# A change to a kernel

A Trainium2 kernel in Tile. Each change is traced through the code before it is run; then its result is given, and at the end why.

## The inputs

From the reference program:

~~~python
kernel_name = 'mk_sandwich_d1_jaxref_r8_cf1b76'
~~~

The reference program's inputs, by name, type and shape:

~~~text
L0_attn_x: float32 [16, 256, 256]
L0_attn_W_Q: float32 [16, 256, 128]
L0_attn_W_K: float32 [16, 256, 128]
L0_attn_W_V: float32 [16, 256, 128]
L0_attn_W_O: float32 [16, 128, 256]
L0_attn_b_Q: float32 [16, 128]
L0_attn_b_K: float32 [16, 128]
L0_attn_b_V: float32 [16, 128]
L0_attn_b_O: float32 [256]
L0_ffn_gate_W_packed: int32 [2048, 128]
L0_ffn_gate_scales: float32 [2048, 8]
L0_ffn_up_W_packed: int32 [2048, 128]
L0_ffn_up_scales: float32 [2048, 8]
L0_ffn_down_W_packed: int32 [256, 1024]
L0_ffn_down_scales: float32 [256, 64]
~~~

## The kernel

This version passes the check below.

~~~python
import math
from collections import deque
from contextlib import ExitStack
import concourse.bass as bass
import concourse.tile as tile
from concourse import mybir
from concourse._compat import with_exitstack
from concourse.masks import make_identity
F32 = mybir.dt.float32
F32R = mybir.dt.float32r
I32 = mybir.dt.int32
BF16 = mybir.dt.bfloat16
AF = mybir.ActivationFunctionType
ALU = mybir.AluOpType
B, S, D, H, E, FF = 16, 256, 256, 16, 128, 2048
P = 128
NT = B * S
TB = 512
NBLK = NT // TB
NG = 8
BIG = 1.0e30
EPS = 1e-5
@with_exitstack
def kernel_body(
    ctx: ExitStack,
    tc: tile.TileContext,
    x: bass.AP,
    wq: bass.AP,
    wk: bass.AP,
    wv: bass.AP,
    wo: bass.AP,
    bq: bass.AP,
    bk: bass.AP,
    bv: bass.AP,
    bo: bass.AP,
    gp: bass.AP,
    gs: bass.AP,
    up: bass.AP,
    us: bass.AP,
    dp: bass.AP,
    ds: bass.AP,
    out: bass.AP,
):
    nc = tc.nc
    qscale = -1.0 / math.sqrt(E)
    const = ctx.enter_context(tc.tile_pool(name="const", bufs=1))
    wp = ctx.enter_context(tc.tile_pool(name="w", bufs=2))
    work = ctx.enter_context(tc.tile_pool(name="work", bufs=2))
    small = ctx.enter_context(tc.tile_pool(name="small", bufs=3))
    dram = ctx.enter_context(tc.tile_pool(name="dram", bufs=1, space=bass.MemoryType.DRAM))
    ps = ctx.enter_context(tc.tile_pool(name="ps", bufs=1, space=bass.MemoryType.PSUM))
    def f(ap):
        return ap.bitcast(F32)
    ident = const.tile([P, P], F32, name="ident")
    make_identity(nc, ident)
    mask = const.tile([P, 2 * P], F32, name="mask")
    nc.gpsimd.memset(mask, 0.0)
    nc.gpsimd.affine_select(
        out=mask[:, P:], in_=mask[:, P:], pattern=[[-1, P]],
        compare_op=ALU.is_ge, fill=BIG, base=0, channel_multiplier=1,
    )
    mhalf = const.tile([P, 4], F32, name="mhalf")
    nc.gpsimd.memset(mhalf, -0.5)
    bqk = const.tile([P, 3, H], F32, name="bqk")
    bqs = const.tile([P, H], F32, name="bqs")
    boT = const.tile([P, 2], F32, name="boT")
    x1d = dram.tile([NT, D], F32, name="x1d")
    XT = {}
    ready = set()
    queue = [None]
    def dma(dst, src):
        if queue[0] is None:
            queue[0] = nc.sync.dma_start(dst, src).ins
            return
        with tc.issue_after(queue[0]):
            queue[0] = nc.sync.dma_start(dst, src).ins
    last = {}
    def run(op, dst, *args, **kw):
        with ExitStack() as behind:
            for m in last.values():
                behind.enter_context(tc.issue_after(m))
            ins = op(dst, *args, **kw)
        last[ins.ins.engine] = ins.ins
        return ins
    V_, G_, A_, N_ = "vgan"
    urgent, behind, splits, idle, made = deque(), deque(), deque(), deque(), deque()
    now = [0]
    late = deque()
    def step(jobs, kinds=None):
        while jobs:
            job, at, kind = jobs[0]
            if kinds and (at > now[0] or kind not in kinds + N_):
                return False
            try:
                to = next(job)
                jobs[0][1:] = (now[0] + to[1], to[0]) if isinstance(to, tuple) else (now[0] + 1, to)
            except StopIteration:
                jobs.popleft()
            if not kinds or kind != N_:
                return True
        return False
    def add(jobs, job, kind):
        jobs.append([job, 0, kind])
    def overdue(time):
        while late and late[0][0] <= time:
            _, do, args = late.popleft()
            do(*args)
    def slot(kinds, *lanes):
        now[0] += 1
        overdue(now[0])
        for jobs in lanes or (splits, urgent, behind, made, idle):
            if step(jobs, kinds):
                return
    def finish(jobs):
        while jobs:
            step(jobs)
            overdue(now[0] + 4)
    def await_(found, key, jobs):
        while key not in found:
            step(jobs)
    def half(t, b, hf):
        r = b * TB + hf * S
        return t[r : r + S, :].rearrange("(t p) d -> p t d", p=P)
    def ln_stats(srcs):
        n = len(srcs)
        st = small.tile([P, 4, 6], F32, tag="st", name="st")
        mv = small.tile([P, 4, 2], F32, tag="mv", name="mv")
        rs = small.tile([P, 4], F32, tag="rs", name="rs")
        for t in range(n):
            run(nc.vector.bn_stats, st[:, t, :], srcs[t])
            if t % 2:
                yield V_
        for t in range(n):
            run(nc.vector.bn_aggr, mv[:, t, :], st[:, t, :])
        run(nc.vector.tensor_scalar, rs[:, :n], mv[:, :n, 1], EPS, None, ALU.add)
        yield G_
        run(nc.gpsimd.tensor_tensor, rs[:, :n], rs[:, :n], mhalf[:, :n], ALU.pow)
        return mv, rs
    def pairs_of_h(ap, out):
        return ap.rearrange("p (two h) -> p two h" if out else "p (h two) -> p two h", two=2)
    def ln_apply(dst, src, mv, rs, t):
        run(nc.gpsimd.tensor_scalar, dst, src, mv[:, t, 0:1], rs[:, t : t + 1], ALU.subtract, ALU.mult)
    def ln_shift(mv, rs, n):
        nb = small.tile([P, 4], F32, tag="nb", name="nb")
        run(nc.vector.scalar_tensor_tensor, nb[:, :n], mv[:, :n, 0], -1.0, rs[:, :n], ALU.mult, ALU.mult)
        return nb
    def ln_apply_act(dst, src, nb, rs, t):
        run(nc.scalar.activation, dst, src, AF.Identity, bias=nb[:, t : t + 1], scale=rs[:, t : t + 1])
    def x_load(src, b, hf, tag=None):
        if tag:
            xs = work.tile([P, 3, D], F32, tag=tag, name="xs")[:, 0:2]
        else:
            xs = work.tile([P, 2, D], F32, tag="xs", name="xs", bufs=4)
        dma(xs, half(src, b, hf))
        return xs
    def wide(name):
        return work.tile([P, 4, D], F32, tag="wide", name=name, bufs=4)
    def spread(hop, tr):
        to = hop.rearrange("(k j) a n -> a j k n", k=4)
        for a in range(4):
            dma(to[a], tr[32 * a : 32 * (a + 1)])
    def turn_tokens(hop, xn):
        tr = wide("xtr").rearrange("p a b -> p (a b)").rearrange("p (k m i) -> p k m i", k=4, m=8)
        for kt in range(2):
            run(
                nc.vector.transpose,
                tr[:, :, 4 * kt : 4 * kt + 4, :].rearrange("p k t i -> p t k i"),
                xn[:, :, kt * P : (kt + 1) * P].rearrange("p t (k j) -> p t k j", k=4),
            )
            yield (V_, 1) if kt == 0 else (N_, 2)
        spread(hop, tr.rearrange("p k m i -> p k (m i)"))
    def split_tokens(key, hop):
        xr = wide("xr")
        dma(xr, hop)
        yield A_, 8
        xr = xr.rearrange("p a (m i) -> p m a i", m=8)
        xt = work.tile([P, 2, 2, TB], F32R, tag="xT", name="xT", bufs=4)
        for kt in range(2):
            src = xr[:, 4 * kt : 4 * kt + 4]
            hi, lo = (xt[:, h, kt, :].rearrange("p (t a i) -> p t a i", t=4, a=4) for h in range(2))
            run(nc.scalar.copy, hi, src)
            run(nc.gpsimd.tensor_tensor, lo, src, f(hi), ALU.subtract)
            if kt == 0:
                yield A_
        XT[key] = xt
        ready.add(key)
    def ln1(b):
        xs = [x_load(x, b, hf) for hf in range(2)]
        yield V_, 7
        mv, rs = yield from ln_stats([xs[hf][:, t, :] for hf in range(2) for t in range(2)])
        xn = wide("xn")
        for t in range(4):
            yield G_
            ln_apply(xn[:, t, :], xs[t // 2][:, t % 2, :], mv, rs, t)
        yield V_
        hop = dram.tile([P, 4, 2 * P], F32, tag="xhop", name="xhop", bufs=2)
        yield from turn_tokens(hop, xn)
        yield N_, 5
        yield from split_tokens((1, b), hop)
    def first_tokens():
        xs = [x_load(x, 0, hf) for hf in range(2)]
        yield V_
        stats = []
        for hf in range(2):
            stats.append((yield from ln_stats([xs[hf][:, t, :] for t in range(2)])))
        w_split(0, "k")
        xn = wide("xn")
        nb = ln_shift(*stats[1], 2)
        for t in range(2):
            mv, rs = stats[0]
            run(
                nc.vector.tensor_scalar,
                xn[:, t, :], xs[0][:, t, :], mv[:, t, 0:1], rs[:, t : t + 1], ALU.subtract, ALU.mult,
            )
        for t in range(2):
            ln_apply_act(xn[:, 2 + t, :], xs[1][:, t, :], nb, stats[1][1], t)
        w_split(0, "q")
        xt = XT[1, 0] = work.tile([P, 2, 2, TB], F32R, tag="xT", name="xT", bufs=4)
        for hf in range(2):
            tp = ps.tile([P, 2, S], F32, tag=("pk", "pq")[hf], name="tpx")
            for kt in range(2):
                for t in range(2):
                    run(
                        nc.tensor.transpose,
                        tp[:, kt, t * P : (t + 1) * P], xn[:, 2 * hf + t, kt * P : (kt + 1) * P], ident,
                    )
            cols = slice(hf * S, (hf + 1) * S)
            hi, lo = xt[:, 0, :, cols], xt[:, 1, :, cols]
            run(nc.scalar.copy, hi, tp)
            run(nc.vector.tensor_tensor, lo, tp, f(hi), ALU.subtract)
        ready.add((1, 0))
    W = {}
    RAW = {}
    WD = {}
    def w_raw(g, n):
        src = {"q": wq, "k": wk, "v": wv, "o": wo}[n]
        raw = work.tile([P, 512], F32, tag="raw", name=f"raw{n}", bufs=6)
        dma(raw, src[g])
        RAW[g, n] = raw
    def w_tile(n):
        return wp.tile([P, 2, 1024 if n == "v" else 512], F32R, tag=f"w{n}", name=f"w{n}", bufs=2)
    def w_view(w):
        return w.rearrange("p s (k c) -> p s k c", k=2)
    HALF = {}
    def w_split(p, n):
        raw = RAW.pop((p, n)).rearrange("p (k c) -> p k c", k=2)
        key, done = p, True
        if n == "v":
            key, done = p // 2, p % 2
            w = HALF.pop(key) if done else w_tile(n)
            if not done:
                HALF[key] = w
            wv_ = w_view(w)[:, :, :, (p % 2) * 256 : (p % 2 + 1) * 256]
        else:
            w = w_tile(n)
            wv_ = w_view(w)
        c = qscale if n == "q" else 1.0
        run(nc.scalar.activation, wv_[:, 0], raw, AF.Copy, scale=c)
        if n in "vo":
            run(nc.gpsimd.tensor_tensor, wv_[:, 1], raw, f(wv_[:, 0]), ALU.subtract)
        else:
            run(nc.vector.scalar_tensor_tensor, wv_[:, 1], raw, c, f(wv_[:, 0]), ALU.mult, ALU.subtract)
        ahead = p + (2 if n == "v" else 1)
        if ahead < NG:
            w_raw(ahead, n)
        if done:
            W[key, n] = w_view(w)
            late.append((now[0] + 4, w_keep, (key, n, w)))
    def w_keep(key, n, w):
        WD[key, n] = dram.tile(list(w.shape), F32, name=f"w{n}{key}")
        dma(WD[key, n], f(w))
    def split(p, n):
        w_split(p, n)
        yield from ()
    def w_get(p, n):
        if p < NG:
            add(splits, split(p, n), A_ if n in "vo" else V_)
        elif p < len(pairs):
            overdue(now[0] + 4)
            if n == "v":
                key, part = p // 2, p % 2
                w = HALF.pop(key) if part else w_tile(n)
                HALF[key] = w
                dma(f(w[:, part]), WD[key % (NG // 2), n][:, part])
                if part:
                    W[key, n] = w_view(HALF.pop(key))
            else:
                w = w_tile(n)
                dma(f(w), WD[p % NG, n])
                W[p, n] = w_view(w)
    MOVING_LAST = ((0, 0), (1, 0), (0, 1))
    STATIONARY_LAST = ((0, 0), (0, 1), (1, 0))
    def mm3(o, terms, passes=STATIONARY_LAST, start=True, stop=True, shared=False):
        todo = [(lhs(a), rhs(c)) for lhs, rhs in terms for a, c in passes]
        for i, (lhs, rhs) in enumerate(todo):
            run(
                nc.tensor.matmul, o, lhs, rhs, start=start and i == 0, stop=stop and i == len(todo) - 1, skip_group_check=shared
            )
    units = [(b, g, j) for b in range(NBLK) for g in range(NG) for j in range(2)]
    N = len(units)
    pairs = [(b, g) for b in range(NBLK) for g in range(NG)]
    Q, K, V, PR, TR, HOP, PT, PH, Z, PO = {}, {}, {}, {}, {}, {}, {}, {}, {}, {}
    after = deque()
    def st_qk(i):
        b, g, j = units[i]
        h = 2 * g + j
        await_(ready, (1, b), urgent)
        await_(W, (i // 2, "k"), splits)
        await_(W, (i // 2, "q"), splits)
        xt = XT[1, b]
        wk_, wq_ = W[i // 2, "k"], W[i // 2, "q"]
        cols = slice(j * E, (j + 1) * E)
        pk = ps.tile([P, TB], F32, tag="pk", name="pk")
        mm3(pk, [(lambda a, kt=kt: wk_[:, a, kt, cols], lambda c, kt=kt: xt[:, c, kt, :]) for kt in range(2)], MOVING_LAST)
        kh = work.tile([P, TB], F32R, tag="kh", name="kh")
        kl = work.tile([P, TB], F32R, tag="kl", name="kl")
        kr = work.tile([P, 2, P], F32, tag="kr", name="kr")
        bias = bqk[:, 1, h : h + 1]
        run(nc.scalar.activation, kh, pk, AF.Identity, bias=bias)
        run(nc.scalar.activation, kr, pk.rearrange("p (a c) -> p a c", a=2)[:, :, 0:P], AF.Identity, bias=bias)
        run(nc.vector.scalar_tensor_tensor, kl, pk, bias, f(kh), ALU.add, ALU.subtract)
        K[i] = (kh, kl, kr)
        pq = ps.tile([P, TB], F32, tag="pq", name="pq")
        mm3(pq, [(lambda a, kt=kt: wq_[:, a, kt, cols], lambda c, kt=kt: xt[:, c, kt, :]) for kt in range(2)], MOVING_LAST)
        qh = work.tile([P, 2, P], F32R, tag="qh", name="qh")
        ql = work.tile([P, 2, P], F32R, tag="ql", name="ql")
        qr = work.tile([P, 2, P], F32, tag="qr", name="qr")
        bias = bqs[:, h : h + 1]
        pq2 = pq.rearrange("p (a c) -> p a c", a=2)
        run(nc.scalar.activation, qh, pq2[:, :, P:], AF.Identity, bias=bias)
        run(nc.scalar.activation, qr, pq2[:, :, 0:P], AF.Identity, bias=bias)
        run(nc.vector.scalar_tensor_tensor, ql, pq2[:, :, P:], bias, f(qh), ALU.add, ALU.subtract)
        Q[i] = (qh, ql, qr)
    def st_v(k):
        w, (hf, bi) = k // 4, divmod(k % 4, 2)
        await_(W, (w, "v"), splits)
        xt, wt = XT[1, w // (NG // 2)], W[w, "v"]
        pv = ps.tile([P, 4 * E], F32, tag="pv", name="pv")
        tok = slice(bi * S + hf * P, bi * S + hf * P + P)
        mm3(pv, [(lambda a, kt=kt: xt[:, a, kt, tok], lambda c, kt=kt: wt[:, c, kt, :]) for kt in range(2)])
        if hf == 0:
            if bi == 0:
                V[w] = [
                    work.tile([P, 2, 4 * E], t, tag=n, name=n) for t, n in ((F32R, "vh"), (F32R, "vl"), (F32, "vr"))
                ]
            vh, vl, _ = V[w]
            run(nc.scalar.copy, vh[:, bi], pv)
            after.append((nc.vector.tensor_tensor, vl[:, bi], pv, f(vh[:, bi]), ALU.subtract))
        else:
            run(nc.scalar.copy, V[w][2][:, bi], pv)
    def st_s(u):
        qh, ql, qr = Q.pop(u)
        kh, kl, kr = K.pop(u)
        pr = work.tile([P, 3, 2, P], F32, tag="pr", name="pr")
        mn = small.tile([P, 2, 2], F32, tag="mn", name="mn")
        sm = small.tile([P, 2, 2], F32, tag="sm", name="sm")
        rc = small.tile([P, 2, 2], F32, tag="rc", name="rc")
        parts = ((0, slice(0, 1)), (1, slice(1, 3)))
        scb = []
        for bi in range(2):
            sc = ps.tile([P, 3 * P], F32, tag="sc", name="sc", bufs=2)
            ks = slice(bi * S, (bi + 1) * S)
            run(nc.tensor.matmul, sc[:, 0:P], qr[:, bi, :], kr[:, bi, :], start=True, stop=True)
            mm3(sc[:, P:], [(lambda a: (qh, ql)[a][:, bi, :], lambda c: (kh, kl)[c][:, ks])])
            for q, cs in ((0, slice(0, P)), (1, slice(P, 3 * P))):
                run(
                    nc.vector.tensor_tensor_reduce,
                    sc[:, cs], sc[:, cs], mask[:, 2 * P - (cs.stop - cs.start) :], scale=1.0, scalar=3.0e38,
                    op0=ALU.add, op1=ALU.min, accum_out=mn[:, bi, q : q + 1],
                )
            scb.append(sc.rearrange("p (a c) -> p a c", a=3))
        while after:
            run(*after.popleft())
        for bi in range(2):
            for q, cs in parts:
                run(
                    nc.scalar.activation, pr[:, cs, bi, :], scb[bi][:, cs, :], AF.Exp,
                    bias=mn[:, bi, q : q + 1], scale=-1.0, accum_out=sm[:, bi, q : q + 1],
                )
            if bi:
                slot(V_, splits, idle, urgent, behind)
            run(nc.vector.reciprocal, rc[:, bi, :], sm[:, bi, :])
            for q, cs in parts:
                run(
                    nc.gpsimd.tensor_scalar, pr[:, cs, bi, :], pr[:, cs, bi, :], rc[:, bi, q : q + 1], 1.0,
                    ALU.mult, ALU.mult,
                )
        PR[u] = pr
    def st_t(u):
        pr = PR.pop(u)
        tr = work.tile([P, 4, 6, 32], F32, tag="tr", name="tr")
        run(
                nc.vector.transpose,
                tr.rearrange("p k m i -> p m k i"), pr.rearrange("p c b (k j) -> p (c b) k j", k=4)
            )
        TR[u] = tr
    def st_w(u):
        HOP[u] = dram.tile([P, 4, 6 * 32], F32, tag="hop", name="hop", bufs=4)
        spread(HOP[u], TR.pop(u).rearrange("p k m i -> p k (m i)"))
    def st_b(u):
        pt = work.tile([P, 4, 6, 32], F32, tag="pt", name="pt")
        dma(pt.rearrange("p a m i -> p a (m i)"), HOP.pop(u))
        PT[u] = pt
    def st_p(u):
        pt = PT.pop(u).rearrange("p a m i -> p m a i")
        ph = work.tile([P, 2, 2, P], F32R, tag="ph", name="ph")
        pl = work.tile([P, 2, 2, P], F32R, tag="pl", name="pl")
        four = [t.rearrange("p c b (a i) -> p (c b) a i", a=4) for t in (ph, pl)]
        run(nc.scalar.copy, four[0], pt[:, 0:4])
        run(nc.gpsimd.tensor_tensor, four[1], pt[:, 0:4], f(four[0]), ALU.subtract)
        PH[u] = (ph, pl, pt)
    def st_z(u):
        b, g, j = units[u]
        ph, pl, pt = PH.pop(u)
        vh, vl, vr = V[u // 4]
        e = slice(u % 4 * E, (u % 4 + 1) * E)
        pz = ps.tile([P, TB], F32, tag="pz", name="pz")
        for bi in range(2):
            o = pz[:, bi * S : (bi + 1) * S]
            mm3(o, [(lambda a: (vh, vl)[a][:, bi, e], lambda c: (ph, pl)[c][:, :, bi, :])], MOVING_LAST, stop=False)
            run(nc.tensor.matmul, o[:, P:], vr[:, bi, e], pt[:, 4 + bi], start=False, stop=True)
        zh = work.tile([P, TB], F32R, tag="zh", name="zh", bufs=3)
        zl = work.tile([P, TB], F32R, tag="zl", name="zl", bufs=3)
        bias = bqk[:, 2, 2 * g + j : 2 * g + j + 1]
        run(nc.scalar.activation, zh, pz, AF.Identity, bias=bias)
        run(nc.vector.scalar_tensor_tensor, zl, pz, bias, f(zh), ALU.add, ALU.subtract)
        Z[u] = (zh, zl)
    def st_o(p, dh):
        b, g = pairs[p]
        await_(W, (p, "o"), splits)
        w = W[p, "o"]
        z = [Z[2 * p + j] for j in range(2)]
        if g == 0:
            PO[b, dh] = ps.tile([P, TB], F32, tag=f"po{dh}", name="po")
        po = PO[b, dh]
        cols = slice(dh * P, (dh + 1) * P)
        mm3(
            po, [(lambda a, j=j: w[:, a, j, cols], lambda c, j=j: z[j][c]) for j in range(2)], MOVING_LAST,
            start=g == 0, stop=g == NG - 1, shared=True,
        )
        if g == NG - 1:
            if dh == 0:
                PO[b] = wide("oT").rearrange("p a b -> p (a b)").rearrange("p (h n) -> p h n", h=2)
            run(nc.scalar.activation, PO[b][:, dh], po, AF.Identity, bias=boT[:, dh : dh + 1])
            if dh == 1:
                add(behind, mid(b, PO.pop(b)), V_)
    def back_tile():
        return wide("oback").rearrange("p a b -> p (a b)").rearrange("p (a h t j) -> p a h t j", a=4, h=2, t=4)
    def back(tr, dh, src):
        return run(
            nc.vector.transpose, tr[:, :, dh].rearrange("p a t j -> p t a j"),
            src.rearrange("p (t a j) -> p t a j", t=4, a=4),
        )
    def back_load(tr):
        hop = dram.tile([P, 4, 2 * P], F32, tag="ohop", name="ohop", bufs=2)
        spread(hop, tr.rearrange("p a h t j -> p a (h t j)"))
        yield N_, 5
        o = wide("o")
        dma(o, hop)
        o = o.rearrange("p k (h t j) -> p t h k j", h=2, t=4)
        return [o[:, t] for t in range(4)]
    def cols4(ap):
        return ap.rearrange("p (h k j) -> p h k j", h=2, k=4)
    HOP2 = {}
    def mid(b, oT):
        tr = back_tile()
        back(tr, 0, oT[:, 0])
        yield V_
        back(tr, 1, oT[:, 1])
        yield N_, 2
        o = yield from back_load(tr)
        xs = [x_load(x, b, hf) for hf in range(2)]
        yield V_, 8
        xt = [xs[t // 2][:, t % 2, :] for t in range(4)]
        mv, rs = yield from ln_stats(o)
        att = wide("att")
        for t in range(4):
            yield G_
            ln_apply(cols4(att[:, t, :]), o[t], mv, rs, t)
        for hf in range(2):
            yield G_
            run(nc.gpsimd.tensor_tensor, xs[hf], xs[hf], att[:, 2 * hf : 2 * hf + 2, :], ALU.add)
        yield V_
        mv, rs = yield from ln_stats(xt)
        for hf in range(2):
            dma(half(x1d, b, hf), xs[hf])
        xn = wide("xn")
        for t in range(4):
            yield G_
            ln_apply(pairs_of_h(xn[:, t, :], True), pairs_of_h(xt[t], False), mv, rs, t)
        yield V_
        HOP2[b] = dram.tile([P, 4, 2 * P], F32, name=f"xhop{b}")
        yield from turn_tokens(HOP2[b], xn)
        ready.add((0, b))
    FW = {}
    FD = {}
    FSRC = {"g": (gp, gs), "u": (up, us), "d": (dp, ds)}
    LD = {}
    def f_load(g, n):
        psrc, ssrc = FSRC[n]
        ld = work.tile([P, 2, 256], F32, tag="raw", name="ld", bufs=6)
        pk, sc = ld[:, 0, :].bitcast(I32), ld[:, 1, :]
        dma(pk, psrc[g])
        dma(sc, ssrc[g].unsqueeze(1).to_broadcast([8, 16, 256]))
        LD[g, n] = pk, sc
    def f_make(g, n, then):
        pk, sc = LD.pop((g, n))
        def small_tile(dtype, name):
            return work.tile([P, 2, 256], dtype, tag="code", name=name, bufs=4)
        c = work.tile([P, 2, 256], I32, tag="raw", name="codes", bufs=6)
        sg, t, v = small_tile(BF16, "sg"), small_tile(BF16, "t"), small_tile(BF16, "v")
        run(nc.vector.tensor_scalar, c[:, 0, :], pk, 15, None, ALU.bitwise_and)
        run(nc.vector.tensor_scalar, c[:, 1, :], pk, 4, 15, ALU.arith_shift_right, ALU.bitwise_and)
        yield V_
        if then:
            f_load(*then)
        run(nc.vector.tensor_scalar, sg, c, 8.0, -2.0, ALU.is_ge, ALU.mult)
        yield V_
        run(nc.vector.tensor_scalar, c, c, 7, None, ALU.bitwise_and)
        yield V_
        run(nc.vector.tensor_scalar, t, c, 2.0, 8.0, ALU.mult, ALU.subtract)
        yield V_
        run(nc.vector.scalar_tensor_tensor, v, c, 0.5, t, ALU.mult, ALU.max)
        yield V_
        run(nc.vector.scalar_tensor_tensor, v, c, 2.0, v, ALU.subtract, ALU.max)
        yield V_
        run(nc.vector.scalar_tensor_tensor, v, sg, 1.0, v, ALU.add, ALU.mult)
        add(made, f_scale(g, n, v, sc), G_)
    def f_scale(g, n, v, sc):
        scb = sc.unsqueeze(1).to_broadcast([P, 2, 256])
        if n == "d":
            full = work.tile([P, 2, 256], F32, tag="raw", name="full", bufs=6)
            w = f_tile(n)
            run(nc.gpsimd.tensor_tensor, full, v, scb, ALU.mult)
            yield A_
            run(nc.scalar.copy, w[:, 0], full)
            run(nc.gpsimd.tensor_tensor, w[:, 1], full, f(w[:, 0]), ALU.subtract)
        else:
            full = work.tile([P, 8, P], F32, tag="eight", name="full", bufs=1)
            run(nc.gpsimd.tensor_tensor, full[:, 0:4].rearrange("p (k c) n -> p k (c n)", k=2), v, scb, ALU.mult)
            w = f_tile("u")
            yield A_
            run(nc.scalar.copy, w[:, 0, 0:4], full[:, 0:4])
            run(nc.gpsimd.tensor_tensor, w[:, 1, 0:4], full[:, 0:4], f(w[:, 0, 0:4]), ALU.subtract)
            yield G_
            a11, a21, a12, a22, s1, s2, s3, s4 = (full[:, m] for m in range(8))
            for o, l, r, op in (
                (s1, a21, a22, ALU.add), (s2, s1, a11, ALU.subtract), (s3, a11, a21, ALU.subtract),
                (s4, a12, s2, ALU.subtract),
            ):
                run(nc.gpsimd.tensor_tensor, o, l, r, op)
            yield A_
            run(nc.scalar.copy, w[:, 0, 4:8], full[:, 4:8])
            run(nc.gpsimd.tensor_tensor, w[:, 1, 4:8], full[:, 4:8], f(w[:, 0, 4:8]), ALU.subtract)
        late.append((now[0] + 4, f_keep, (g, n, w)))
    def f_tile(n):
        if n == "d":
            return wp.tile([P, 2, 2, 256], F32R, tag="fd", name="wd", bufs=2)
        if n == "g":
            return wp.tile([P, 2, 1024], F32R, tag="wv", name="wg", bufs=2).rearrange("p s (m c) -> p s m c", m=8)
        return wp.tile([P, 2, 8, P], F32R, tag="fs", name="wu", bufs=2)
    def f_keep(g, n, w):
        FD[g, n] = dram.tile(list(w.shape), F32, name=f"f{n}{g}")
        dma(FD[g, n], f(w))
    def f_get(k, n):
        sb, g = divmod(k, NG)
        if sb < NSB:
            while (g, n) not in FD:
                step(made if made else idle)
                overdue(now[0] + 4)
            w = f_tile(n)
            dma(f(w), FD[g, n])
            FW[k, n] = w
    NSB = NBLK // 2
    NGRP = NSB * NG
    X = {}
    I = {}
    def x_ops(sb):
        xr = []
        for b in (2 * sb, 2 * sb + 1):
            xr.append(wide("xr"))
            dma(xr[-1], HOP2[b])
        yield A_, 8
        def block(kt, bb):
            return xr[bb].rearrange("p a (m i) -> p m a i", m=8)[:, 4 * kt : 4 * kt + 4]
        def four(ap):
            return ap.rearrange("p (t a i) -> p t a i", t=4, a=4)
        ops = X[sb] = {}
        def put(name, hi, lo, src):
            run(nc.scalar.copy, four(hi), src)
            run(nc.gpsimd.tensor_tensor, four(lo), src, f(four(hi)), ALU.subtract)
            ops[name] = hi, lo
        def pair():
            t = work.tile([P, 2, 2, TB], F32R, tag="xT", name="xT", bufs=4)
            return [(t[:, 0, k], t[:, 1, k]) for k in range(2)]
        def less(o, a, b):
            run(nc.gpsimd.tensor_tensor, o, a, b, ALU.subtract)
        x11, x12, x21, x22 = block(0, 0), block(0, 1), block(1, 0), block(1, 1)
        p1, p2 = pair()
        put("11", *p1, x11)
        yield A_
        put("21", *p2, x21)
        yield G_
        t1, t3, t4 = x11, x12, x21
        less(t1, x12, x11)
        yield G_
        less(t3, x22, x12)
        yield G_
        t2 = four(sb_tile("raw", "xsum", 6))
        less(t2, x22, t1)
        yield A_
        p1, p2 = pair()
        put("t2", *p1, t2)
        yield G_
        less(t4, t2, x21)
        yield A_
        put("t1", *p2, t1)
        yield A_
        w = w_tile("k")
        put("t3", w[:, 0], w[:, 1], t3)
        yield A_
        w = w_tile("q")
        put("22", w[:, 0], w[:, 1], x22)
        yield A_
        hi = work.tile([P, TB], F32R, tag="ph", name="xh")
        lo = work.tile([P, TB], F32R, tag="pl", name="xl")
        put("t4", hi, lo, t4)
    def sb_tile(tag, name, bufs):
        return work.tile([P, TB], F32, tag=tag, name=name, bufs=bufs)
    class Two:
        def __init__(self, k, n):
            self.k, self.n = k, n
            self.w = FW[k, n]
            self.tag = "pk" if n == "g" else "pq"
        def product(self, bank, slot_, op, start):
            sb = self.k // NG
            while sb not in X or op not in X[sb]:
                step(made)
                overdue(now[0] + 4)
            hl = X[sb][op]
            mm3(bank, [(lambda a: self.w[:, a, slot_], lambda c: hl[c])], MOVING_LAST, start=start, shared=True)
        def copy(self, bank, tag, bufs=2):
            t = sb_tile(tag, "part", bufs)
            run(nc.scalar.copy, t, bank)
            return t
        def done(self, c, bb, a, op, b, now_=True):
            t = sb_tile("raw", "sum", 6)
            todo = [(nc.vector.tensor_tensor, t, a, b, op)]
            if now_:
                run(*todo.pop())
            if self.n == "g":
                todo.append((nc.scalar.activation, t, t, AF.Gelu_apprx_tanh))
                GE[self.k, c, bb] = t
            else:
                todo.append((nc.vector.tensor_tensor, t, t, GE.pop((self.k, c, bb)), ALU.mult))
                tag, pool = (("vh", work), ("vl", work), ("vr", work), ("wo", wp))[2 * bb + c]
                i = pool.tile([P, 2, TB], F32R, tag=tag, name="inter", bufs=2)
                todo.append((nc.scalar.copy, i[:, 0], t))
                todo.append((nc.vector.tensor_tensor, i[:, 1], t, f(i[:, 0]), ALU.subtract))
                I[self.k, c, bb] = i, todo[-1]
            pending.extend(todo)
        def m1(self):
            self.a = ps.tile([P, TB], F32, tag=self.tag, name="pa")
            self.product(self.a, 0, "11", True)
            self.m1_ = self.copy(self.a, "kh")
        def m2(self):
            d = ps.tile([P, TB], F32, tag="sc", name="pd2", bufs=2)
            self.product(d, 2, "21", True)
            self.done(0, 0, d, ALU.add, self.m1_)
        def m6(self):
            self.product(self.a, 5, "t2", False)
            self.u2 = self.copy(self.a, "kl")
        def m5(self):
            self.f = ps.tile([P, TB], F32, tag="sc", name="pf", bufs=2)
            self.product(self.f, 4, "t1", True)
            self.m5_ = self.copy(self.f, "zh", 3)
        def m7(self):
            self.product(self.a, 6, "t3", False)
            self.u3 = self.copy(self.a, "zl", 3)
            self.done(1, 1, self.u3, ALU.add, self.m5_, False)
        def m3(self):
            self.product(self.f, 7, "22", False)
            self.done(0, 1, self.f, ALU.add, self.u2)
        def m4(self):
            e = ps.tile([P, TB], F32, tag="sc", name="pe", bufs=2)
            self.product(e, 3, "t4", True)
            self.done(1, 0, self.u3, ALU.subtract, e)
    GE = {}
    GRP = {}
    pending = deque()
    def part(k, name):
        if k < NGRP:
            for n in "gu":
                if (k, n) not in GRP:
                    GRP[k, n] = Two(k, n)
                due = [pending.popleft() for _ in range(min(len(pending), 2 if len(pending) > 4 else 1))]
                getattr(GRP[k, n], name)()
                for op in due:
                    run(*op)
    def quarter(k, c, bb):
        t, last_op = I[k, c, bb]
        while last_op in pending:
            run(*pending.popleft())
        return t
    ACC = {}
    X1 = {}
    def st_d(k, bb, dh):
        if not 0 <= k < NGRP:
            return
        sb, g = divmod(k, NG)
        b = 2 * sb + bb
        w = FW[k, "d"]
        tags = (("po0", "po1"), ("pv", "pz"))[bb]
        if g == 0:
            ACC[b, dh] = ps.tile([P, TB], F32, tag=tags[dh], name="pd")
        po = ACC[b, dh]
        cols = slice(dh * P, (dh + 1) * P)
        i = [quarter(k, c, bb) for c in range(2)]
        mm3(
            po, [(lambda a, c=c: w[:, a, c, cols], lambda s, c=c: i[c][:, s]) for c in range(2)], MOVING_LAST,
            start=g == 0, stop=g == NG - 1, shared=True,
        )
        if g == NG - 1:
            if sb < NSB - 1:
                if dh == 0:
                    ACC[b] = back_tile()
                back(ACC[b], dh, po)
                if dh == 1:
                    add((urgent, behind)[bb], end(b, ACC.pop(b)), N_)
            else:
                if dh == 0:
                    ACC[b] = wide("oT").rearrange("p a b -> p (a b)").rearrange("p (h n) -> p h n", h=2)
                run(nc.scalar.copy, ACC[b][:, dh], po)
                if dh == 1:
                    add(urgent, end_now(b, ACC.pop(b), tags), V_)
    def end(b, tr):
        o = yield from back_load(tr)
        yield V_, 8
        mv, rs = yield from ln_stats(o)
        yield V_
        nb = ln_shift(mv, rs, 4)
        for t in range(4):
            yield A_
            run(nc.scalar.activation, o[t], o[t], AF.Identity, bias=nb[:, t : t + 1], scale=rs[:, t : t + 1])
            to = cols4(X1[b][t // 2][:, t % 2, :])
            run(nc.gpsimd.tensor_tensor, to, to, o[t], ALU.add)
        yield N_, 2
        for hf in range(2):
            dma(half(out, b, hf), X1[b][hf])
    def end_now(b, oT, tags):
        yield V_
        tp = []
        for hf in range(2):
            tp.append(ps.tile([P, 2, D], F32, tag=tags[hf], name="tpo"))
            for t in range(2):
                for dh in range(2):
                    run(
                        nc.tensor.transpose,
                        tp[hf][:, t, dh * P : (dh + 1) * P], oT[:, dh, (2 * hf + t) * P : (2 * hf + t + 1) * P], ident,
                    )
        o = [tp[t // 2][:, t % 2, :] for t in range(4)]
        mv, rs = yield from ln_stats(o)
        nb = ln_shift(mv, rs, 4)
        fa = wide("fa")
        for t in range(2):
            ln_apply_act(fa[:, t, :], o[t], nb, rs, t)
        for t in range(2, 4):
            run(
                nc.vector.tensor_scalar,
                fa[:, t, :], o[t], mv[:, t, 0:1], rs[:, t : t + 1], ALU.subtract, ALU.mult,
            )
        for hf in (1, 0):
            run(nc.vector.tensor_tensor, X1[b][hf], X1[b][hf], fa[:, 2 * hf : 2 * hf + 2, :], ALU.add)
            dma(half(out, b, hf), X1[b][hf])
    first = first_tokens()
    next(first)
    for n in "kqv":
        w_raw(0, n)
    dma(bqk[:, 0, :], bq)
    dma(bqk[:, 1, :], bk)
    dma(bqk[:, 2, :], bv)
    dma(boT, bo)
    w_raw(1, "v")
    w_raw(0, "o")
    warm = ps.tile([P, 4, P], F32, tag="pz", name="warm")
    for n in range(24):
        run(nc.tensor.transpose, warm[:, n % 4, :], ident, ident)
    add(urgent, first, V_)
    finish(urgent)
    run(nc.gpsimd.tensor_scalar, bqs, bqk[:, 0, :], qscale, 1.0, ALU.mult, ALU.mult)
    for p in range(2):
        w_split(p, "v")
    w_get(2, "v")
    def weights(*of):
        for pn, n in of:
            if pn > {"o": -1, "v": 2}.get(n, 0):
                w_get(pn, n)
    for i in range(-4, N + 2):
        p = i // 2
        odd = i % 2 == 1
        if p >= 0 and not odd and p < len(pairs):
            b, g = pairs[p]
            if g == 0 and b + 1 < NBLK:
                add(urgent, ln1(b + 1), N_)
            if b == 0 and g == 7:
                pieces = [(fg, n) for fg in range(NG) for n in "gud"]
                f_load(*pieces[0])
                for m, piece in enumerate(pieces):
                    add(idle, f_make(*piece, pieces[m + 1] if m + 1 < len(pieces) else None), V_)
            if b == NBLK - 1 and g == 2:
                add(made, x_ops(0), N_)
        if not odd:
            weights((p + 3, "k"), (p + 3, "q"))
        if 0 <= i + 3 < N:
            st_s(i + 3)
        slot(V_)
        if i + 4 < N:
            st_qk(i + 4)
        slot(V_, urgent, behind)
        slot(G_)
        slot(G_)
        if 0 <= i + 3 < N:
            st_t(i + 3)
        if 0 <= p - 1 < len(pairs):
            st_o(p - 1, i % 2)
        if 0 <= i < N:
            st_z(i)
        if 0 <= i + 1 < N:
            st_p(i + 1)
        if i + 4 < N:
            st_v(i + 4)
        elif after:
            run(*after.popleft())
        if 0 <= i + 2 < N:
            st_b(i + 2)
        if 0 <= i + 3 < N:
            st_w(i + 3)
        if odd:
            weights((p + 1, "o"), (p + 5, "v"))
        slot(A_ + G_)
        if N - 9 <= i < N - 7:
            f_get(0, "ug"[i - (N - 9)])
        if i >= N - 3:
            for name in (("m1",), ("m2",), ("m6",), (), ())[i - (N - 3)]:
                part(0, name)
    def parts(k, *names):
        for name in names:
            part(k, name)
    for k in range(NGRP + 1):
        sb, g = divmod(k, NG)
        if k < NGRP:
            if g == 2 and sb + 1 < NSB:
                while not {(0, 2 * sb + 2), (0, 2 * sb + 3)} <= ready:
                    step(behind)
                add(made, x_ops(sb + 1), N_)
            if g == NG - 1:
                for b in (2 * sb, 2 * sb + 1):
                    X1[b] = [x_load(x1d, b, hf, ("pr", "tr")[b % 2]) for hf in range(2)]
        if k > 0:
            parts(k, "m1", "m2")
        st_d(k - 1, 1, 0)
        for at, n in (k, "d"), (k + 1, "g"), (k + 1, "u"):
            f_get(at, n)
        slot(V_)
        slot(A_ + G_)
        if k > 0:
            parts(k, "m6")
        parts(k, "m5")
        slot(V_)
        slot(A_ + G_)
        st_d(k - 1, 1, 1)
        slot(V_)
        slot(A_ + G_)
        parts(k, "m7", "m3")
        st_d(k - 1, 0, 0)
        slot(V_)
        slot(A_ + G_)
        parts(k, "m4")
        st_d(k - 1, 0, 1)
        slot(V_)
        slot(A_ + G_)
    finish(urgent)
_OUTS = [((NT, D), "float32")]
def kernel(**inputs):
    import numpy as np
    import concourse.bacc as bacc
    from concourse.bass_utils import run_bass_kernel_spmd
    a = {n.removeprefix("L0_"): np.asarray(v) for n, v in inputs.items()}
    def heads(w):
        return w.reshape(NG, 2, 2, P, E).transpose(0, 3, 2, 1, 4).reshape(NG, P, 512)
    def rows(w):
        return w.reshape(NG, P, 2, P).transpose(0, 3, 2, 1).reshape(NG, P, 256)
    def row_scales(s):
        return s.reshape(NG, P, 2, 8).transpose(0, 3, 2, 1).reshape(NG, 8, 256)
    laid = {
        "x": a["attn_x"].reshape(NT, D),
        "wq": heads(a["attn_W_Q"]),
        "wk": heads(a["attn_W_K"]),
        "wv": heads(a["attn_W_V"]),
        "wo": a["attn_W_O"].reshape(NG, 2, E, D).transpose(0, 2, 1, 3).reshape(NG, P, 512),
        "bq": a["attn_b_Q"].T,
        "bk": a["attn_b_K"].T,
        "bv": a["attn_b_V"].T,
        "bo": a["attn_b_O"].reshape(2, P).T,
        "gp": rows(a["ffn_gate_W_packed"]),
        "gs": row_scales(a["ffn_gate_scales"]),
        "up": rows(a["ffn_up_W_packed"]),
        "us": row_scales(a["ffn_up_scales"]),
        "dp": a["ffn_down_W_packed"].reshape(D, NG, P).transpose(1, 2, 0),
        "ds": a["ffn_down_scales"].reshape(D, NG, 8).transpose(1, 2, 0),
    }
    nc = bacc.Bacc("TRN2", target_bir_lowering=False, num_devices=1, dynamic_dma_scratch_size=1024)
    arrays, args = {}, []
    for name, v in laid.items():
        v = np.ascontiguousarray(v)
        arrays[f"in_{name}"] = v
        args.append(nc.dram_tensor(f"in_{name}", v.shape, mybir.dt.from_np(v.dtype), kind="ExternalInput").ap())
    for i, (shape, dtype) in enumerate(_OUTS):
        dt = mybir.dt.from_np(np.dtype(dtype))
        args.append(nc.dram_tensor(f"out_{i}", shape, dt, kind="ExternalOutput").ap())
    with tile.TileContext(nc) as tc:
        kernel_body(tc, *args)
    r = run_bass_kernel_spmd(nc, [arrays], core_ids=[0])
    return r.results[0]["out_0"].reshape(B, S, D)
~~~

## The check

Each version is built for the chip and then run in the instruction-level simulator with its race detector on. The run must end, and the outputs must be finite and agree with the reference within bounds. A version can fail by a data race, a semaphore race, a deadlock, NaN or inf, wrong values, a read of memory that it has not written, or a refusal by the build. The simulator fills memory that was never written with NaN and refuses most reads of bytes that still belong to an earlier tile. Tile gives a tile its slot at its first write; tiles of one tag take their slots in the order in which the code first writes them, while other ready work may be reordered; a deadlock over slots is found when the kernel is built. The race detector takes semaphore waits and drains, with what follows from them, as order. Queue order serves between TensorE's matmuls and transposes, except in the row-tile case below; on another engine it does not order a compute instruction's write after an earlier compute instruction's read, whatever the distance. It also counts as data races, when nothing orders them, two engines on one PSUM bank and 32-partition quadrant, reads included; two matmuls from different row tiles of one tiling mode into one bank and quadrant; and two Pool instructions in which different Q7 cores both read or both write the same 16 partitions, the cores being counted from each operand's start partition. A wait on an engine's compute instruction covers its earlier compute instructions. Most reads of SBUF or PSUM bytes last written under another tensor's name are refused, padding included.

## Change 1, to the kernel above

~~~diff
--- before.py
+++ after.py
@@ -83,7 +83,7 @@
         last[ins.ins.engine] = ins.ins
         return ins
     V_, G_, A_, N_ = "vgan"
-    urgent, behind, splits, idle, made = deque(), deque(), deque(), deque(), deque()
+    urgent, behind, splits, idle, made, spare = (deque() for _ in range(6))
     now = [0]
     late = deque()
     def step(jobs, kinds=None):
@@ -108,7 +108,7 @@
     def slot(kinds, *lanes):
         now[0] += 1
         overdue(now[0])
-        for jobs in lanes or (splits, urgent, behind, made, idle):
+        for jobs in lanes or (splits, urgent, behind, made, spare, idle):
             if step(jobs, kinds):
                 return
     def finish(jobs):
@@ -621,10 +621,15 @@
         yield A_
         w = w_tile("q")
         put("22", w[:, 0], w[:, 1], x22)
-        yield A_
-        hi = work.tile([P, TB], F32R, tag="ph", name="xh")
-        lo = work.tile([P, TB], F32R, tag="pl", name="xl")
-        put("t4", hi, lo, t4)
+        def last_one():
+            hi = work.tile([P, TB], F32R, tag="ph", name="xh")
+            lo = work.tile([P, TB], F32R, tag="pl", name="xl")
+            put("t4", hi, lo, t4)
+        if sb == 0:
+            ops["last"] = last_one
+        else:
+            yield A_
+            last_one()
     def sb_tile(tag, name, bufs):
         return work.tile([P, TB], F32, tag=tag, name=name, bufs=bufs)
     class Two:
@@ -635,7 +640,7 @@
         def product(self, bank, slot_, op, start):
             sb = self.k // NG
             while sb not in X or op not in X[sb]:
-                step(made)
+                step(spare)
                 overdue(now[0] + 4)
             hl = X[sb][op]
             mm3(bank, [(lambda a: self.w[:, a, slot_], lambda c: hl[c])], MOVING_LAST, start=start, shared=True)
@@ -807,8 +812,8 @@
                 f_load(*pieces[0])
                 for m, piece in enumerate(pieces):
                     add(idle, f_make(*piece, pieces[m + 1] if m + 1 < len(pieces) else None), V_)
-            if b == NBLK - 1 and g == 2:
-                add(made, x_ops(0), N_)
+            if b == NBLK - 1 and g == 0:
+                add(spare, x_ops(0), N_)
         if not odd:
             weights((p + 3, "k"), (p + 3, "q"))
         if 0 <= i + 3 < N:
@@ -846,13 +851,14 @@
     def parts(k, *names):
         for name in names:
             part(k, name)
+    X[0].pop("last")()
     for k in range(NGRP + 1):
         sb, g = divmod(k, NG)
         if k < NGRP:
             if g == 2 and sb + 1 < NSB:
                 while not {(0, 2 * sb + 2), (0, 2 * sb + 3)} <= ready:
                     step(behind)
-                add(made, x_ops(sb + 1), N_)
+                add(spare, x_ops(sb + 1), N_)
             if g == NG - 1:
                 for b in (2 * sb, 2 * sb + 1):
                     X1[b] = [x_load(x1d, b, hf, ("pr", "tr")[b % 2]) for hf in range(2)]
~~~

### Trace

1. The diff, in order.
   - A sixth deque `spare` joins the job lanes.
   - `slot` tries `spare` after `made` and before `idle`.
   - `x_ops` wraps its final step (tags `ph`, `pl`, operand `t4`) in `last_one`. For `sb == 0` the closure is stored as `ops["last"]`; otherwise it runs after `yield A_`.
   - `product` steps `spare` instead of `made` while its operand is missing.
   - `x_ops(0)` is queued on `spare` at b=7, g=0 (i=112) instead of on `made` at g=2 (i=116). It touches `wide`, `xT`, `raw`, `wk`, `wq`.
   - `X[0].pop("last")()` is added before the FFN loop.
   - `x_ops(sb + 1)` goes to `spare`.

2. Does every name exist? `(deque() for _ in range(6))` unpacks into six names. `last_one` closes over `put`, `work` and `t4`, and `t4` is assigned `x21` before the closure is defined. `x_ops` is still a generator. `product` asks only for "11", "21", "t2", "t1", "t3", "22" and "t4", so the callable under "last" is never unpacked as `hi, lo`. This closes.

3. Are the sources written at i=112? `dma(xr[-1], HOP2[b])` needs HOP2[0] and HOP2[1]. `mid(0)` and `mid(1)` are queued on `behind` when blocks 0 and 1 end (i=17 and i=33), and `turn_tokens` spreads into those DRAM tiles. `behind` is first-in first-out and gets slots at every i, so both are traced many blocks before i=112. Tile sees the DRAM write and the later read. Closed.

4. Does `x_ops(0)` finish before `X[0].pop("last")()`? A KeyError would stop the build otherwise. One i has six ticks: the slot in `st_s`, slot V, slot V on named lanes, G, G, A+G. Call the tick before i=112's first one t0.
   - i=112 tick 2: the two loads are issued; A is due at t0+10.
   - i=113 tick 6: "11". i=114 tick 6: "21".
   - i=115 ticks 4, 5, 6: t1, t3, t2. i=116 tick 6: put "t2".
   - `mid(6)` sits in `behind`, ahead of `spare`. It takes V in i=114, loads in about i=114 to 115, and its statistics start in about i=117. Its G steps take ticks 4 to 6 of i=117 and i=118 and tick 4 of i=119.
   - i=119 tick 5: less t4. Tick 6: put "t1".
   - i=120: mid's G steps again. i=121 tick 6: "t3". i=122 tick 6: "22" and `ops["last"]`.

   The loop ends at i=129, seven iterations later. Could leftovers in `made` delay this? Making 24 pieces costs 168 V steps from i=14, with up to two slots per i reaching `idle`, so about i=100 to 110. A small overrun still leaves A and G slots for `spare`. The pop finds its key.

5. Can the early product calls spin? `part(0, "m1")` at i=125 wants "11", m2 at i=126 wants "21", and m6 at i=127 wants "t2"; all exist by i=116. m4, which wants "t4", first runs inside the FFN loop, after `last_one`. For sb=1 the job is queued at k=2 with about thirteen steps and five A+G slots per k; if it were late, `step(spare)` reaches it, since it is in `spare`. The spin closes.

6. `wk` and `wq` have two slots each. Does the x tile starve attention weights? The last request is `weights((p + 3, "k"), ...)` with p=60, at i=120; step 4 places `w_tile("k")` at i=121 and `w_tile("q")` at i=122, after it. The margin is one iteration, so the earlier order needs testing too. Suppose the x tile came before w63. It would hold one slot until m7 of k=7, and w63 would need w62 released. w62's last readers are `st_qk(124)` and `st_qk(125)`, traced at i=120 and i=121, and the DMA queue would stall at w63. What does the tensor queue need before `st_qk(125)`? `st_z(120)` needs PT loaded by `st_b` at i=118, before the stall, and `st_p(121)` uses the load from i=119. Neither depends on a DMA behind w63, so no cycle forms. It would cost time only.

7. `wide` has four slots. x_ops holds xr[0] and xr[1] from i=112. xr[1] goes after put "22" (i=122), while xr[0] stays because `t4` is `x21`, block(1,0) of it, until `last_one`. Other first writes after them:
   - oT6 takes slot three and oback6 slot four.
   - o6 waits for oT6, which the two `back` transposes release. att6 waits for oback6, released by `spread`.
   - xn6 waits for o6 or att6; all reads of both are traced before xn6.
   - xtr6 takes the other one.

   Two free slots are always enough. oT7 at i=128 meets only xr[0] held. mid(7)'s later steps come from the FFN loop's slots, and `last_one` is traced before that loop. Scheduling cannot hang here.

8. `xT` has four slots: blocks 0 to 7 make eight tiles, and each `pair()` is one tile, so x_ops(0) writes the ninth and tenth. Those need the slots of blocks 4 and 5, whose readers ended before i=112. Block 7's tile keeps its slot for `st_v` up to i=123. `raw` has six slots; `xsum` needs one and is last read by the t4 subtraction, so it does not pin the pool.

9. `ph` and `pl` have two slots of 2048 bytes per partition; `[P, TB]` and `[P, 2, 2, P]` in F32R agree. `last_one` comes after `st_z(127)`, the last attention reader, so its slots are free by earlier work. x_ops(1) takes the other slot while group 0's m4 reads go on to k=7. x_ops(2) then waits for releases already traced. No tag grows, so space is unchanged.

10. Are values preserved? Updates go in place: t1 overwrites x11 after put "11"; t3 overwrites x12 after t1 read it; t4 overwrites x21 after put "21". `last_one` then reads t4 from xr[0], which nothing else writes since the tile is live until that read. The ScalarE copy and the GpSimd subtraction are the same instructions as before, SBUF to SBUF; the Trainium skill's PSUM page bars GpSimd only from PSUM. The copy-to-subtract dependency crosses engines and gets Tile's semaphore.

11. Weighing: the riskiest new access is `last_one`'s read of `t4` in a `wide` slot held across the end of attention. It is closed by the two or three slots left to `mid` and by `X[0].pop("last")()` standing before the first m4. The second risk, a missing key, has about seven iterations of margin. The forecast is that the version passes, with some doubt left for the slot counts.

Verdict before the run: it passes the check (chance of passing: 88 in 100).

### Result

The version passed the check. It also gave the right result on a Trainium2 chip.

## Why change 1 passed

A near version deadlocked:

~~~text
DeadlockException: Deadlock detected!
Tile v_13789 (needed by I-14111, InstTensorScalarPtr from kernel.py::82) is waiting for a slot of tag 'code' of pool 'work' (bufs=4); all of that tag's slots are held by sg_13787, t_13788, v_12804, v_13243.
If the tiles on a line above must be live at the same time, raise bufs= for their tag or give some of them another tag.
  line 927, in kernel: with tile.TileContext(nc) as tc:
~~~

From that version to this one:

~~~diff
--- before.py
+++ after.py
@@ -84,5 +84,5 @@
         return ins
     V_, G_, A_, N_ = "vgan"
-    urgent, behind, splits, idle, made = deque(), deque(), deque(), deque(), deque()
+    urgent, behind, splits, idle, made, spare = (deque() for _ in range(6))
     now = [0]
     late = deque()
@@ -109,5 +109,5 @@
         now[0] += 1
         overdue(now[0])
-        for jobs in lanes or (splits, urgent, behind, made, idle):
+        for jobs in lanes or (splits, urgent, behind, made, spare, idle):
             if step(jobs, kinds):
                 return
@@ -641,5 +641,5 @@
             sb = self.k // NG
             while sb not in X or op not in X[sb]:
-                step(made)
+                step(spare)
                 overdue(now[0] + 4)
             hl = X[sb][op]
@@ -814,5 +814,5 @@
                     add(idle, f_make(*piece, pieces[m + 1] if m + 1 < len(pieces) else None), V_)
             if b == NBLK - 1 and g == 0:
-                add(made, x_ops(0), N_)
+                add(spare, x_ops(0), N_)
         if not odd:
             weights((p + 3, "k"), (p + 3, "q"))
@@ -859,5 +859,5 @@
                 while not {(0, 2 * sb + 2), (0, 2 * sb + 3)} <= ready:
                     step(behind)
-                add(made, x_ops(sb + 1), N_)
+                add(spare, x_ops(sb + 1), N_)
             if g == NG - 1:
                 for b in (2 * sb, 2 * sb + 1):
~~~

The easiest place to break is the `code` tag (`bufs=4`). Each `f_make` takes `sg`, `t` and `v`, and only `f_scale`, queued by `add(made, f_scale(g, n, v, sc), G_)`, reads `v` for the last time. `step` tries only `jobs[0]`.

The near version put `x_ops(0)` on `made` at `g == 0`. It then heads that deque while it waits for its due times and A or G slots, so later `f_scale` jobs stand behind it. `idle` still advances `f_make`. The message shows the outcome: `v_12804` and `v_13243` are held beside `sg_13787` and `t_13788`, and `v_13789` finds no slot. The message names no cycle. Likely the Pool reads that free the old `v` tiles follow Pool work needing Vector work behind the blocked write.

Here `add(spare, x_ops(0), N_)` leaves `made` to `f_scale`, and `made` precedes `spare` in `slot`, so scaling is served first and `v` tiles go free. `while sb not in X or op not in X[sb]` now steps `spare`, where the job lies. The code and the message point to a rule: a slot's last reader must not be queued behind a job that can lag its producer where that reader then depends on work behind the blocked write, unless the tag's `bufs` covers the tiles held meanwhile or some of them get another tag. The earlier kernel also used `made`, but at `g == 2`, four iterations later, likely with too few pieces left to fill the tag.

The trace in hindsight. No step decided the real risk: tag `code` is never traced, so the pass was reached without it.

Step 4 is false: 'Making 24 pieces costs 168 V steps from i=14', 'so about i=100 to 110'. The product 24 × 7 = 168 is right, but the near run still creates `v_13789` while two older `v` tiles are held behind the job queued at i=112, so making went on past 112. The dated schedule in steps 4 to 6 rests on that guess, including 'all exist by i=116'.

The result settles the doubts over the `last` key, the `wide` slots and the w63 order; the build found no cycle and no missing key.

To carry over. When a long job is moved earlier on a first-in first-out job queue, check which jobs behind it hold the last reads of tiles whose producers run from another queue, and count those tiles against the tag's `bufs`.
